# Attention phase: output projection moved from the shared fill bank to the rotating PSUM bank pairs, with its own semaphores and schedule

A Trainium2 kernel in raw Bass, reviewed for correctness before it was run.

## The reference

~~~python
import numpy as np
import jax
import jax.numpy as jnp
def _softmax(x, axis=-1):
    return jax.nn.softmax(x, axis=axis)
def _gelu(x):
    return jax.nn.gelu(x, approximate=True)
def _silu(x):
    return jax.nn.silu(x)
def _sigmoid(x):
    return jax.nn.sigmoid(x)
def _layernorm(x, axis=-1, eps=1e-05):
    m = jnp.mean(x, axis=axis, keepdims=True)
    v = jnp.var(x, axis=axis, keepdims=True)
    return (x - m) / jnp.sqrt(v + eps)
def _scatter_add(tgt, idx, src, axis=0):
    return tgt.at[idx].add(src)
def _segment_sum(src, seg, n):
    return jax.ops.segment_sum(src, seg, n)
kernel_name = 'mk_hybrid_d1_jaxref_r4_d2869d'
def setup_inputs(seed: int=0):
    np.random.seed(seed)
    _w = jnp.asarray
    def _L0_attn_a_setup():
        import jax, jax.numpy as jnp
        import numpy as np
        NUM_HEADS = 16
        CHUNK = 64
        RMS_EPS = 1.1920928955078125e-07
        def _forward(x, w_in, w_out):
            B, S, D = x.shape
            H, hd, C = (NUM_HEADS, D // NUM_HEADS, CHUNK)
            proj = x @ w_in.T
            q, k, v, a, g = jnp.split(proj, 5, axis=-1)
            rs = lambda t: t.reshape(B, S, H, hd)
            q, k, v, a, g = map(rs, (q, k, v, a, g))
            q = q * jax.lax.rsqrt(jnp.mean(q * q, axis=-1, keepdims=True) + RMS_EPS)
            k = jnp.tanh(k)
            a = jnp.clip(jax.nn.sigmoid(a + 2.0), 0.6, 0.9995)
            u = k * v
            NC = S // C
            a_r = a.reshape(B, NC, C, H, hd).transpose(1, 0, 2, 3, 4)
            u_r = u.reshape(B, NC, C, H, hd).transpose(1, 0, 2, 3, 4)
            def step(state, au):
                a_c, u_c = au
                prefix = jnp.cumprod(a_c, axis=1)
                acc = jnp.cumsum(u_c / jnp.maximum(prefix, 1e-06), axis=1)
                states = prefix * (state[:, None] + acc)
                return (states[:, -1], states)
            state0 = jnp.zeros((B, H, hd), dtype=jnp.float32)
            _, mem = jax.lax.scan(step, state0, (a_r, u_r))
            memory = mem.transpose(1, 0, 2, 3, 4).reshape(B, S, H, hd)
            gate = jax.nn.sigmoid(g)
            y = gate * (q * memory) + (1.0 - gate) * v
            return y.reshape(B, S, D) @ w_out.T
        key = jax.random.key(seed)
        k1, k2, k3 = jax.random.split(key, 3)
        B, S, D = (2, 1024, 512)
        x = jax.random.normal(k1, (B, S, D), dtype=jnp.float32)
        w_in = jax.random.normal(k2, (5 * D, D), dtype=jnp.float32) * 0.02
        w_out = jax.random.normal(k3, (D, D), dtype=jnp.float32) * 0.02
        return {'x': x, 'w_in': w_in, 'w_out': w_out}
    _L0_attn_a_in = _L0_attn_a_setup()
    def _L0_attn_b_setup():
        import jax, jax.numpy as jnp
        import numpy as np
        H = 16
        def _split_heads(x, h):
            B, T, D = x.shape
            return x.reshape(B, T, h, D // h).transpose(0, 2, 1, 3)
        key = jax.random.key(seed)
        ks = jax.random.split(key, 7)
        B, T, D = (2, 512, 512)
        s = 0.02
        return {'x': jax.random.normal(ks[0], (B, T, D), dtype=jnp.float32), 'Wq1': jax.random.normal(ks[1], (D, D), dtype=jnp.float32) * s, 'Wq2': jax.random.normal(ks[2], (D, D), dtype=jnp.float32) * s, 'Wk': jax.random.normal(ks[3], (D, D), dtype=jnp.float32) * s, 'Wv': jax.random.normal(ks[4], (D, D), dtype=jnp.float32) * s, 'Wlam': jax.random.normal(ks[5], (D, H), dtype=jnp.float32) * s, 'Wo': jax.random.normal(ks[6], (D, D), dtype=jnp.float32) * s}
    _L0_attn_b_in = _L0_attn_b_setup()
    def _L0_ffn_setup():
        import jax, jax.numpy as jnp
        import numpy as np
        GROUP_SIZE = 64
        def ternary_quant(w_fp32, g=GROUP_SIZE):
            w = w_fp32.astype(jnp.bfloat16)
            w_g = w.reshape(-1, g)
            scale = jnp.clip(jnp.mean(jnp.abs(w_g), axis=-1, keepdims=True), 1e-08, None)
            q = jnp.clip(jnp.round(w_g / scale), -1, 1)
            w_hat = (q * scale).reshape(w.shape)
            return w + jax.lax.stop_gradient(w_hat - w)
        def rms_norm(x):
            eps = jnp.finfo(x.dtype).eps.astype(jnp.float32)
            xf = x.astype(jnp.float32)
            inv = jax.lax.rsqrt(jnp.mean(xf * xf, axis=-1, keepdims=True) + eps)
            return (xf * inv).astype(x.dtype)
        key = jax.random.key(seed)
        k1, k2, k3 = jax.random.split(key, 3)
        B, S, D = (2, 512, 512)
        H = 4 * D
        x = jax.random.normal(k1, (B, S, D), dtype=jnp.float32).astype(jnp.bfloat16)
        w_gate_up = jax.random.normal(k2, (2 * H, D), dtype=jnp.float32) * 0.02
        w_proj = jax.random.normal(k3, (D, H), dtype=jnp.float32) * 0.02
        return {'x': x, 'w_gate_up': w_gate_up, 'w_proj': w_proj}
    _L0_ffn_in = _L0_ffn_setup()
    _d = {'L0_attn_a_x': _L0_attn_a_in['x'], 'L0_attn_a_w_in': _L0_attn_a_in['w_in'], 'L0_attn_a_w_out': _L0_attn_a_in['w_out'], 'L0_attn_b_Wq1': _L0_attn_b_in['Wq1'], 'L0_attn_b_Wq2': _L0_attn_b_in['Wq2'], 'L0_attn_b_Wk': _L0_attn_b_in['Wk'], 'L0_attn_b_Wv': _L0_attn_b_in['Wv'], 'L0_attn_b_Wlam': _L0_attn_b_in['Wlam'], 'L0_attn_b_Wo': _L0_attn_b_in['Wo'], 'L0_ffn_w_gate_up': _L0_ffn_in['w_gate_up'], 'L0_ffn_w_proj': _L0_ffn_in['w_proj']}
    _x0 = _d['L0_attn_a_x']
    _d['L0_attn_a_x'] = jax.random.normal(jax.random.fold_in(jax.random.key(seed), 1), (2, 1024, 512), dtype=_x0.dtype)
    del _x0
    return _d
def reference(L0_attn_a_x, L0_attn_a_w_in, L0_attn_a_w_out, L0_attn_b_Wq1, L0_attn_b_Wq2, L0_attn_b_Wk, L0_attn_b_Wv, L0_attn_b_Wlam, L0_attn_b_Wo, L0_ffn_w_gate_up, L0_ffn_w_proj):
    def _L0_attn_a_ref(x, w_in, w_out):
        import jax, jax.numpy as jnp
        import numpy as np
        NUM_HEADS = 16
        CHUNK = 64
        RMS_EPS = 1.1920928955078125e-07
        def _forward(x, w_in, w_out):
            B, S, D = x.shape
            H, hd, C = (NUM_HEADS, D // NUM_HEADS, CHUNK)
            proj = x @ w_in.T
            q, k, v, a, g = jnp.split(proj, 5, axis=-1)
            rs = lambda t: t.reshape(B, S, H, hd)
            q, k, v, a, g = map(rs, (q, k, v, a, g))
            q = q * jax.lax.rsqrt(jnp.mean(q * q, axis=-1, keepdims=True) + RMS_EPS)
            k = jnp.tanh(k)
            a = jnp.clip(jax.nn.sigmoid(a + 2.0), 0.6, 0.9995)
            u = k * v
            NC = S // C
            a_r = a.reshape(B, NC, C, H, hd).transpose(1, 0, 2, 3, 4)
            u_r = u.reshape(B, NC, C, H, hd).transpose(1, 0, 2, 3, 4)
            def step(state, au):
                a_c, u_c = au
                prefix = jnp.cumprod(a_c, axis=1)
                acc = jnp.cumsum(u_c / jnp.maximum(prefix, 1e-06), axis=1)
                states = prefix * (state[:, None] + acc)
                return (states[:, -1], states)
            state0 = jnp.zeros((B, H, hd), dtype=jnp.float32)
            _, mem = jax.lax.scan(step, state0, (a_r, u_r))
            memory = mem.transpose(1, 0, 2, 3, 4).reshape(B, S, H, hd)
            gate = jax.nn.sigmoid(g)
            y = gate * (q * memory) + (1.0 - gate) * v
            return y.reshape(B, S, D) @ w_out.T
        return _forward(x, w_in, w_out)
    def _L0_attn_b_ref(x, Wq1, Wq2, Wk, Wv, Wlam, Wo):
        import jax, jax.numpy as jnp
        import numpy as np
        H = 16
        def _split_heads(x, h):
            B, T, D = x.shape
            return x.reshape(B, T, h, D // h).transpose(0, 2, 1, 3)
        B, T, D = x.shape
        d = D // H
        q1 = _split_heads(x @ Wq1, H)
        q2 = _split_heads(x @ Wq2, H)
        k = _split_heads(x @ Wk, H)
        v = _split_heads(x @ Wv, H)
        q = jnp.concatenate([q1, q2], axis=1)
        k2 = jnp.repeat(k, 2, axis=1)
        v2 = jnp.repeat(v, 2, axis=1)
        scale = 1.0 / jnp.sqrt(jnp.asarray(d, dtype=x.dtype))
        scores = jnp.einsum('bhqd,bhkd->bhqk', q, k2) * scale
        causal = jnp.tril(jnp.ones((T, T), dtype=bool))
        scores = jnp.where(causal, scores, jnp.finfo(scores.dtype).min)
        p = jax.nn.softmax(scores, axis=-1)
        y = jnp.einsum('bhqk,bhkd->bhqd', p, v2)
        y1, y2 = (y[:, :H], y[:, H:])
        lam = jax.nn.sigmoid(x @ Wlam).transpose(0, 2, 1)[..., None]
        y = y1 - lam * y2
        y = y.transpose(0, 2, 1, 3).reshape(B, T, D)
        return y @ Wo
    def _L0_ffn_ref(x, w_gate_up, w_proj):
        import jax, jax.numpy as jnp
        import numpy as np
        GROUP_SIZE = 64
        def ternary_quant(w_fp32, g=GROUP_SIZE):
            w = w_fp32.astype(jnp.bfloat16)
            w_g = w.reshape(-1, g)
            scale = jnp.clip(jnp.mean(jnp.abs(w_g), axis=-1, keepdims=True), 1e-08, None)
            q = jnp.clip(jnp.round(w_g / scale), -1, 1)
            w_hat = (q * scale).reshape(w.shape)
            return w + jax.lax.stop_gradient(w_hat - w)
        def rms_norm(x):
            eps = jnp.finfo(x.dtype).eps.astype(jnp.float32)
            xf = x.astype(jnp.float32)
            inv = jax.lax.rsqrt(jnp.mean(xf * xf, axis=-1, keepdims=True) + eps)
            return (xf * inv).astype(x.dtype)
        wq_gu = ternary_quant(w_gate_up)
        gu = jnp.einsum('bsd,hd->bsh', x, wq_gu)
        gate, up = jnp.split(gu, 2, axis=-1)
        h = jax.nn.silu(gate) * up
        hn = rms_norm(h)
        wq_p = ternary_quant(w_proj)
        return jnp.einsum('bsh,dh->bsd', hn, wq_p)
    x = L0_attn_a_x
    x = x + _L0_attn_a_ref(_layernorm(x, axis=-1), L0_attn_a_w_in, L0_attn_a_w_out)
    x = x + _L0_ffn_ref(_layernorm(x, axis=-1), L0_ffn_w_gate_up, L0_ffn_w_proj)
    x = x + _L0_attn_b_ref(_layernorm(x, axis=-1), L0_attn_b_Wq1, L0_attn_b_Wq2, L0_attn_b_Wk, L0_attn_b_Wv, L0_attn_b_Wlam, L0_attn_b_Wo)
    x = x + _L0_ffn_ref(_layernorm(x, axis=-1), L0_ffn_w_gate_up, L0_ffn_w_proj)
    return x
_drawn_inputs = setup_inputs
def setup_inputs(seed=0):
    import zlib
    import numpy as np
    out = dict(_drawn_inputs(seed))
    spreads = {}
    factors = {'L0_attn_b_Wq1': 8.0,
     'L0_attn_b_Wq2': 8.0,
     'L0_attn_b_Wk': 8.0,
     'L0_attn_b_Wv': 3.486,
     'L0_attn_b_Wlam': 8.0,
     'L0_attn_b_Wo': 3.527}
    for name, (base, spread) in spreads.items():
        noise = np.random.default_rng([zlib.crc32(name.encode()), seed]).standard_normal(out[name].shape)
        drawn = base * np.exp(spread * noise) if base else spread * noise
        out[name] = jnp.asarray(drawn.astype(out[name].dtype))
    for name, factor in factors.items():
        out[name] = (out[name] * factor).astype(out[name].dtype)
    return out
~~~

## The kernel before

This version passed the check below.

Parts that the change does not touch are left out, as marked.

~~~python
from contextlib import ExitStack
import concourse.bass as bass
from concourse import mybir
F32 = mybir.dt.float32
F32R = mybir.dt.float32r
BF16 = mybir.dt.bfloat16
F16 = mybir.dt.float16
ALU = mybir.AluOpType
ACT = mybir.ActivationFunctionType
AX = mybir.AxisListType
ds = bass.ds
P = 128
D = 512
NB, S = 2, 1024
NT = NB * S
BLK = 512
NBLK = NT // BLK
TPB = BLK // P
KT = D // P
HEADS, HD = 16, 32
CH = 64
NCH = BLK // CH
HID = 4 * D
MT = HID // P
GROUP = 64
FLOOR = 1e-6
LN_EPS = 1e-5
RMS_EPS = 1.1920928955078125e-07
UP = 1024.0
# ... lines 30 to 40 left out
class Norm:
    def __init__(self, nc, ctx, tag, core, rows=None):
        sem = lambda n: ctx.enter_context(nc.semaphore(f"{tag}_{n}"))
        sb = lambda n, w, dt=F32: ctx.enter_context(nc.sbuf_tensor(f"{tag}_{n}", [P, w], dt))
# ... lines 45 to 52 left out
    def dve(self, v, blk, turn, split):
# ... lines 54 to 69 left out
        for t in range(TPB):
            if t >= 2:
                eng.wait_ge(self.turned, turn * TPB + t - 1)
            eng.tensor_scalar(self.rows[t % 2][:, :], x[:, ds(blk * (TPB * D) + t * D, D)],
                              self.mv[:, 2 * t:2 * t + 1], self.inv[:, t:t + 1],
                              ALU.subtract, ALU.mult).then_inc(self.rows_ready, 1)
        if split:
            for t in range(TPB):
                eng.wait_ge(self.high_stored, turn * TPB + t + 1)
                eng.tensor_tensor(self.half(blk, 1, t), self.bank(t), self.half(blk, 0, t),
                                  ALU.subtract).then_inc(self.stored, 1)
    def half(self, blk, which, t):
        h = self.core["hT16"]
        return h[:, ds(blk * (2 * KT * BLK) + which * KT * BLK, KT * BLK)].rearrange(
            "p (k t) -> p k t", k=KT)[:, :, t * P:(t + 1) * P]
    def bank(self, t):
        return self.core["norm_banks"][t % 2][:, :].rearrange("p (k t) -> p k t", k=KT)
    def act(self, eng, blk, turn, split):
        eng.wait_ge(self.var_ready, turn + 1)
        eng.activation(self.root[:, :], self.var[:, :], ACT.Sqrt).then_inc(self.root_ready, 1)
        for t in range(TPB):
            eng.wait_ge(self.turned, turn * TPB + t + 1)
            if split:
                eng.activation(self.half(blk, 0, t), self.bank(t), ACT.Copy).then_inc(self.high_stored, 1)
            else:
                h = self.core["hT"][:, ds(blk * (KT * BLK), KT * BLK)].rearrange(
# ... lines 96 to 106 left out
def phase_start(nc, core, x_in):
    with ExitStack() as ctx:
        sem = lambda n: ctx.enter_context(nc.semaphore(n))
# ... lines 110 to 120 left out
        def _(pool):
# ... lines 122 to 126 left out
            pool.affine_select(out=core["ident"][:, :], in_=core["ident"][:, :], compare_op=ALU.not_equal,
                               fill=1.0, base=0, pattern=[[-1, P]], channel_multiplier=1).then_inc(const_ready, 1)
        @block.vector
        def _(dve):
# ... lines 131 to 159 left out
COL = {n: i * D for i, n in enumerate(("q", "k", "v", "a", "g"))}
PROJ = ("k", "v", "a", "q", "g")
def phase_gated(nc, core, w_inT, w_outT, w_guT, w_pT):
    with ExitStack() as ctx:
        sem = lambda n: ctx.enter_context(nc.semaphore("a_" + n))
        sb = lambda n, w, dt=F32: ctx.enter_context(nc.sbuf_tensor("a_" + n, [P, w], dt))
# ... lines 166 to 191 left out
        NQ = 3
        QB = KT * NQ
        block = ctx.enter_context(nc.Block())
        W = core["W"]
        @block.sync
        def _(sp):
# ... lines 198 to 201 left out
            sp.dma_start(wout[:, :].rearrange("p (k n) -> p k n", k=KT),
                         w_outT.rearrange("(k p) n -> p k n", p=P)).then_inc(wo_loaded, 16)
            with sp.Fori(0, NBLK) as i:
                for c in range(KT):
                    for j in range(NQ):
# ... lines 207 to 210 left out
                        else:
                            src = w_pT[ds(i * (KT * P) + c * P, P), :]
                        sp.dma_start(stage[:, :], src).then_inc(piece_loaded, 16)
        @block.tensor
        def _(pe):
            def output(i):
                pe.wait_ge(wo_loaded, 16)
                pe.wait_ge(y_ready, i * KT + KT)
                for t in range(TPB):
                    if t >= 2:
                        pe.wait_ge(out_added, i * TPB + t - 1)
                    for k in range(KT):
                        last = pe.matmul(bank[6 + t % 2][:, :], yT[:, k * BLK + t * P:k * BLK + (t + 1) * P],
                                         wout[:, k * D:(k + 1) * D], start=(k == 0), stop=(k == KT - 1))
                    last.then_inc(out_done, 1)
            def project(i, first):
                for c in range(KT):
                    for j, name in enumerate(PROJ):
# ... lines 229 to 240 left out
                        if 1 <= j <= NQ:
# ... lines 242 to 244 left out
                            pe.matmul(bank[5][:, :], core["groupones"][:, :], wabs[m % 2][:, :], start=True,
                                      stop=True).then_inc(group_summed, 1)
                        if j == 1 and c == 1 and not first:
                            norm.pe(pe, i - 1)
                        if j == 4:
                            pe.wait_ge(evac, i * (6 * KT) + 4 + 6 * c + 5)
                            pe.wait_ge(rms_root, i * KT + c + 1)
                            pe.matmul(bank[4][:, :], core["headones"][:, :], qq[:, :], start=True,
                                      stop=True).then_inc(rms_summed, 1)
                    if c == 0 and not first:
                        output(i - 1)
# ... lines 256 to 258 left out
            output(NBLK - 1)
            pe.wait_ge(out_added, NBLK * TPB)
            norm.pe(pe, NBLK - 1)
        @block.scalar
        def _(act):
# ... lines 264 to 273 left out
            def turn(i, first):
                for c in range(KT):
# ... lines 276 to 281 left out
                    act.wait_ge(k_used, i * KT + c + 1)
                    act.activation(k_sb[:, :], src, ACT.Tanh).then_inc(evac, 1)
                    src = take(1)
                    act.wait_ge(tile_used, i * KT + c + 1)
                    act.activation(v_sb[c % 2][:, :], src, ACT.Copy).then_inc(evac, 1)
                    if c == 1 and not first:
                        norm.act(act, i - 1, i - 1, True)
                    piece(i, c * NQ + 1)
                    src = take(2)
                    act.wait_ge(a_used, i * KT + c + 1)
                    act.activation(a_sb[:, :], src, ACT.Sigmoid, bias=core["two"][:, 0:1]).then_inc(evac, 1)
                    src = take(3)
                    act.wait_ge(qq_used, i * KT + c + 1)
                    act.activation(q_sb[:, :], src, ACT.Copy).then_inc(evac, 1)
                    act.activation(qq[:, :], src, ACT.Square).then_inc(evac, 1)
                    piece(i, c * NQ + 2)
                    src = take(4)
                    act.activation(g_sb[c % 2][:, :], src, ACT.Sigmoid).then_inc(evac, 1)
                    act.wait_ge(rms_summed, i * KT + c + 1)
                    act.activation(root[:, :], bank[4][:, :], ACT.Sqrt, bias=core["eps"][:, 0:1],
# ... lines 302 to 307 left out
        def _(pool):
            pool.sem_inc(made, 2)
            with pool.Fori(0, NBLK) as i:
                p = Steps(pool, gp, per=3 * QB, turn=i)
                for c in range(KT):
                    for j in range(NQ):
# ... lines 314 to 325 left out
                        else:
                            dst = W[:, ds(i * (KT * D) + (KT * 2 * HID + c * D), D)]
                        pool.tensor_tensor(dst, wb[n % 2][:, :], s, ALU.add).then_inc(made, 1)
                assert p.k == p.per
        @block.vector
        def _(dve):
# ... lines 332 to 337 left out
            v.settle()
            def finish(v, i):
                for t in range(TPB):
                    dve.wait_ge(out_done, i * TPB + t + 1)
                    xt = core["x"][:, ds(i * (TPB * D) + t * D, D)]
                    v.did(dve.tensor_tensor(xt, xt, bank[6 + t % 2][:, :], ALU.add))
# ... lines 344 to 416 left out
def phase_ffn(nc, core, tag, out):
    with ExitStack() as ctx:
        sem = lambda n: ctx.enter_context(nc.semaphore(f"{tag}_{n}"))
        sb = lambda n, w, dt=F32: ctx.enter_context(nc.sbuf_tensor(f"{tag}_{n}", [P, w], dt))
# ... lines 421 to 437 left out
        def _(pe):
# ... lines 439 to 445 left out
            def normalised(j):
                if norm:
                    pe.wait_ge(norm.stored, j * TPB + TPB)
            def up(i, before=None):
                for m in range(MT):
                    g, u = bank[m % 2 * 2], bank[m % 2 * 2 + 1]
# ... lines 452 to 467 left out
            def sum_squares(i):
                pe.wait_ge(sq_added, i * MT + MT)
                pe.wait_ge(hidden, i * MT + MT + 2)
                pe.matmul(bank[2][:, :], core["ones"][:, :], acc[:, :], start=True, stop=True).then_inc(summed, 1)
            def finish(j, following=None):
                if out is not None:
                    pe.wait_ge(down_loaded, 16)
# ... lines 475 to 501 left out
        def square(act, i, m):
            act.wait_ge(hidden, i * MT + m + 3)
            act.wait_ge(sq_added, i * MT + m - 1) if m >= 2 else None
            act.activation(sq[m % 2][:, :], h[:, m * BLK:(m + 1) * BLK], ACT.Square).then_inc(squared, 1)
        @block.scalar
# ... lines 507 to 556 left out
        def _(dve):
            dve.sem_inc(added, TPB)
            def finish(v, j):
                for t in range(TPB):
                    dve.wait_ge(down, j * TPB + TPB + t + 1)
# ... lines 562 to 567 left out
            def add_square(i, m):
# ... lines 569 to 571 left out
                else:
                    dve.wait_ge(sq_added, i * MT + m)
                    dve.tensor_tensor(acc[:, :], acc[:, :], sq[m % 2][:, :], ALU.add).then_inc(sq_added, 1)
            def gated_unit(i, m):
                dve.wait_ge(gated, i * MT + m + 1)
# ... lines 577 to 585 left out
            def low_half(i, m):
                a, b = m * BLK, (m + 1) * BLK
                dve.wait_ge(high, i * MT + m + 1)
                dve.tensor_tensor(lo[:, a:b], h[:, a:b], hi[:, a:b], ALU.subtract).then_inc(low, 1)
            def halves(v, i):
                invert(v, i)
# ... lines 592 to 647 left out
CQ = S // BLK
QT = S // P
HPT = P // HD
HT = HEADS // HPT
SCALE = 1.0 / HD ** 0.5
TURNS = NB * HT
UNITS = 2 * TURNS
STEPS = [(c, kt) for c in range(CQ) for kt in range(TPB * (c + 1))]
NS = len(STEPS)
ROWS = [(0, 0), (1, 0), (2, 0), (3, 0), (4, 0), (4, 1), (5, 0), (5, 1), (6, 0), (6, 1), (7, 0), (7, 1)]
NR = len(ROWS)
assert NR == NS
LEAD = NR + 2
HEAD_AT = [0, 2, 1, 3]
CHUNK_LAST = [max(s for s in range(NS) if STEPS[s][0] == c) for c in range(CQ)]
def step_width(s):
    c, kt = STEPS[s]
    return max(kt * P - c * BLK, 0)
PARTS = {"k": KT, "q": KT, "v": KT}
FIRST_HALF = {(0, 0): "k0", (2, 0): "den1", (2, 1): "k1", (5, 0): "den0", (5, 1): "q0", (7, 1): "q1",
              (9, 1): "out4", (10, 0): "out5", (10, 1): "neg0", (11, 0): "out6", (11, 1): "out7"}
SECOND_HALF = {(0, 0): "q0", (2, 0): "den1", (2, 1): "q1", (5, 0): "den0", (5, 1): "v0", (7, 1): "v1",
               (9, 1): "out0", (10, 0): "out1", (10, 1): "neg0", (11, 0): "out2", (11, 1): "out3"}
NORM_AT = {(3, 0): 0, (4, 0): 1, (6, 0): 2, (7, 0): 3}
INVERT_AT = {3: (1, 0), 4: (1, 1), 6: (0, 0), 7: (0, 1)}
TAKE_AT = {5: 1, 8: 0}
def job_from(u, i, place):
    r, w = divmod(u, 2)
    name = (SECOND_HALF if w else FIRST_HALF).get((i, place), "none0")
    kind, n, last = name[:-1], int(name[-1]), r == TURNS - 1
    if last and (i, place) in NORM_AT:
        return ("norm", w, NORM_AT[i, place])
    if kind == "k" and not last:
        return ("k", r + 1, n)
    if kind == "q" and not last:
        return ("q", r + 1, w, n)
    if kind == "den" and u >= n:
        return ("den", u - n, n)
    if kind == "out" and r + w:
        return ("out", r - 1 + w, n)
    if kind == "neg" and u + 1 < UNITS:
        return ("neg", u + 1)
    if kind == "v" and r // 2 + 1 < TURNS // 2:
        return ("v", r // 2 + 1, 2 * (r % 2) + n)
    return None
PROLOGUE = [("k", 0, 0), ("k", 0, 1), ("q", 0, 0, 0), ("q", 0, 0, 1),
            ("lam", 0), ("lam", 1), ("lam", 2), ("lam", 3), ("q", 0, 1, 0), ("q", 0, 1, 1), ("v", 0, 0), ("v", 0, 1),
            ("neg", 0), ("v", 0, 2), ("v", 0, 3)]
PROLOGUE_BANKS = [0, 1, 2, 3] + [7, 6] * 5 + [7]
PROLOGUE_AFTER_ROW = {0: [4], 2: [5], 3: [6], 5: [7], 6: [8], 7: [9], 9: [10], 11: [11, 12, 13], 13: [14]}
EPILOGUE = [("den", UNITS - 1, 1)] + [("out", TURNS - 1, t) for t in range(TPB, QT)]
EPILOGUE_BANKS = [7, 0, 1, 2, 3]
PLACES = [(u, i, place) for u in range(UNITS) for i in range(NS) for place in range(2)]
PART_AT, ENDING, STEADY = {}, {}, []
for _n, _at in enumerate(PLACES):
    _job = job_from(*_at)
    if _job:
        STEADY.append(_job)
        _parts = PARTS.get(_job[0], 1)
        for _part in range(_parts):
            assert PLACES[_n + _part] not in PART_AT, (_job, PLACES[_n + _part])
            PART_AT[PLACES[_n + _part]] = (_job, _part)
        ENDING[PLACES[_n + _parts - 1]] = _job
JOBS = PROLOGUE + STEADY + EPILOGUE
JOB_BANK = PROLOGUE_BANKS + [7] * len(STEADY) + EPILOGUE_BANKS
NTH = {job: n for n, job in enumerate(JOBS)}
assert len(NTH) == len(JOBS) == len(JOB_BANK)
ON_DVE = [job[0] in ("out", "norm") for job in JOBS]
FREED_BY_DVE = [sum(ON_DVE[:n + 1]) for n in range(len(JOBS))]
FREED_BY_ACT = [n + 1 - FREED_BY_DVE[n] for n in range(len(JOBS))]
LAST_ON_BANK = [max([m for m in range(n) if JOB_BANK[m] == JOB_BANK[n]], default=None) for n in range(len(JOBS))]
def row_in(u, i):
    n = u * NS + i + LEAD
    return divmod(n, NR) if n < UNITS * NR else None
PAIR_USES = [("row", *divmod(n, NR), a) for n in range(LEAD) for a in range(2)]
for _u in range(UNITS):
    for _i in range(NS):
        PAIR_USES += [("score", _u, _i, a) for a in range(2)]
        if row_in(_u, _i):
            PAIR_USES += [("row", *row_in(_u, _i), a) for a in range(2)]
PAIR_NTH = {use: n for n, use in enumerate(PAIR_USES)}
def summed_by(u, s):
    return sum(1 for t in range(NS) if STEPS[t][1]) * u + sum(1 for t in range(s + 1) if STEPS[t][1])
def phase_attention(nc, core, wq1, wq2, wk, wv, wlam, wo):
    with ExitStack() as ctx:
        sem = lambda n: ctx.enter_context(nc.semaphore("b_" + n))
        sb = lambda n, w, dt=F32: ctx.enter_context(nc.sbuf_tensor("b_" + n, [P, w], dt))
        wk_sl = [sb(f"wk{i}", KT * P) for i in range(2)]
        wq_sl = [[sb(f"wq{w}{i}", KT * P) for i in range(2)] for w in range(2)]
        wo_sl = [sb(f"wo{i}", D) for i in range(2)]
# ... lines 738 to 752 left out
        lam_dram = nc.dram_tensor("lam_rows", [HEADS, NT], F32).ap()
        wk_loaded, wo_loaded = [sem(f"wk_loaded{i}") for i in range(2)], [sem(f"wo_loaded{i}") for i in range(2)]
        wq_loaded = [[sem(f"wq_loaded{w}{i}") for i in range(2)] for w in range(2)]
        wv_loaded, lam_loaded = sem("wv_loaded"), sem("lam_loaded")
        lam_kept, lamT_loaded = sem("lam_kept"), sem("lamT_loaded")
        filled, fill_copied, fill_added = sem("filled"), sem("fill_copied"), sem("fill_added")
        row_done, row_max, neg_ready, bias_ready = (
            sem("row_done"), sem("row_max"), sem("neg_ready"), sem("bias_ready"))
        scored, exped, weighed, summed = sem("scored"), sem("exped"), sem("weighed"), sem("summed")
        y_copied, y_ready = sem("y_copied"), sem("y_ready")
        turn_ready, high_kept = sem("turn_ready"), sem("high_kept")
        early_var, early_root = sem("early_var"), sem("early_root")
        e_stats, e_mv = sb("e_stats", CQ * TPB * 6), sb("e_mv", CQ * TPB * 2)
        e_var, e_root, e_inv = (sb(n, CQ * TPB) for n in ("e_var", "e_root", "e_inv"))
        vec, nvec, const_ready, pconst = sem("s_vec"), sem("s_nvec"), sem("const_ready"), sem("pconst")
        norm = Norm(nc, ctx, "n2", core, rows=y_part)
        early_rows = [sb(f"early_rows{i}", D) for i in range(2)]
        bank, x, hT = core["banks"], core["x"], core["hT"]
        block = ctx.enter_context(nc.Block())
        def strip(tile, j, lo, hi):
            return tile[j * HD:(j + 1) * HD, lo:hi]
        def heads(tile):
            return tile[:, :].rearrange("p (j q) -> p j q", j=HPT)
        def pair_banks(use):
            at = PAIR_NTH[use] % 3 * 2
            return core["psum"][:, at * BLK:(at + 2) * BLK].rearrange("p (j q) -> p j q", j=2)
# ... lines 779 to 784 left out
        def _(sp):
            def by_rows(w, h):
                return w.rearrange("(k p) n -> p k n", p=P)[:, :, h * P:(h + 1) * P]
            def key_weights(r):
                sp.dma_start(wk_sl[r % 2][:, :].rearrange("p (k n) -> p k n", k=KT),
                             by_rows(wk, r % HT)).then_inc(wk_loaded[r % 2], 16)
            def query_weights(r, w):
                dst = wq_sl[w][r % 2][:, :].rearrange("p (k n) -> p k n", k=KT)
                src = by_rows((wq1, wq2)[w], r % HT)
                for j in range(HPT):
                    sp.dma_start(dst[:, :, j * HD:(j + 1) * HD],
                                 src[:, :, HEAD_AT[j] * HD:(HEAD_AT[j] + 1) * HD]).then_inc(wq_loaded[w][r % 2], 16)
            def out_weights(r):
                sp.dma_start(wo_sl[r % 2][:, :], wo[r % HT * P:(r % HT + 1) * P, :]).then_inc(
                    wo_loaded[r % 2], 16)
            key_weights(0)
# ... lines 801 to 811 left out
            for b in range(NB):
                sp.wait_ge(fill_copied, FREED_BY_ACT[NTH[("lam", b * CQ + CQ - 1)]])
                sp.dma_start(lam_dram[:, b * S:(b + 1) * S], yT[b][0:HEADS, :]).then_inc(lam_kept, 16)
            sp.wait_ge(lam_kept, 16 * NB)
            for r in range(TURNS):
                if r + 2 < TURNS:
                    sp.wait_ge(filled, NTH[("q", r, 1, 1)] + 1)
                    key_weights(r + 2)
                    for w in range(2):
                        query_weights(r + 2, w)
                if r:
                    sp.wait_ge(y_ready, 4 * r)
                b, h = divmod(r, HT)
                for hh in range(HPT):
                    sp.dma_start(lamT[hh * HD:(hh + 1) * HD, :],
                                 lam_dram[h * HPT + hh:h * HPT + hh + 1, b * S:(b + 1) * S].to_broadcast([HD, S])
                                 ).then_inc(lamT_loaded, 16)
                if 2 <= r + 1 < TURNS:
                    sp.wait_ge(fill_added, FREED_BY_DVE[NTH[("out", r - 1, QT - 1)]])
                    out_weights(r + 1)
        @block.tensor
        def _(pe):
            def free(n):
                m = LAST_ON_BANK[n]
                if m is not None:
                    if ON_DVE[m]:
                        pe.wait_ge(fill_added, FREED_BY_DVE[m])
                    else:
                        pe.wait_ge(fill_copied, FREED_BY_ACT[m])
            def project(weights, r, c, k, to):
                at = ((r // HT * CQ + c) * KT + k) * BLK
                return pe.matmul(to, weights[:, k * P:(k + 1) * P], hT[:, at:at + BLK],
                                 start=(k == 0), stop=(k == KT - 1))
            def fill(job, part):
# ... lines 846 to 876 left out
                    _, u, c = job
                    pe.wait_ge(summed, summed_by(u, CHUNK_LAST[c]))
                    for j in range(HPT):
                        rows = slice(HEAD_AT[j] * HD, (HEAD_AT[j] + 1) * HD)
                        last = pe.matmul(to[rows, :], core["ones"][:, 0:HD], heads(total[(u * CQ + c) % 2])[:, j],
                                         start=True, stop=True)
                elif kind == "neg":
                    pe.wait_ge(neg_ready, job[1] + 1)
                    last = pe.transpose(to[:, 0:P], neg2[:, :], core["ident"][:, :])
                elif kind == "out":
                    _, r, t = job
                    if t == 0:
                        pe.wait_ge(wo_loaded[r % 2], 16 * (r // 2 + 1))
                    pe.wait_ge(y_ready, 4 * r + 3 + t // TPB)
                    last = pe.matmul(to, yT[r % 2][:, t * P:(t + 1) * P], wo_sl[r % 2][:, :], start=True, stop=True)
                else:
                    _, blk, t = job
                    pe.wait_ge(turn_ready, blk * TPB + t + 1)
                    for k in range(KT):
                        last = pe.transpose(to[:, k * P:(k + 1) * P], early_rows[t % 2][:, k * P:(k + 1) * P],
                                            core["ident"][:, :])
                if part == PARTS.get(kind, 1) - 1:
                    last.then_inc(filled, 1)
            def fill_all(job):
                for part in range(PARTS.get(job[0], 1)):
                    fill(job, part)
            def take_pair(use):
                n = PAIR_NTH[use]
                if n >= 3:
                    kind, u, s, a = PAIR_USES[n - 3]
                    if kind == "row":
                        pe.wait_ge(row_max, (u * NR + s) * 2 + a + 1)
                    else:
                        pe.wait_ge(exped, (u * NS + s) * 2 + a + 1)
                return pair_banks(use)
            def row(u, n):
                qt, kc = ROWS[n]
                r, w = divmod(u, 2)
                if n == 0:
                    pe.wait_ge(fill_copied, FREED_BY_ACT[NTH[("q", r, w, CQ - 1)]])
                hi = min((kc + 1) * BLK, (qt + 1) * P)
                width, diagonal = hi - kc * BLK, kc == qt // TPB
# ... lines 919 to 921 left out
                                     strip(kT[w][r % 2], j, kc * BLK, hi), start=True, stop=not diagonal)
                    if j % 2 and not diagonal:
                        last.then_inc(row_done, 1)
                if diagonal:
                    for j in range(HPT):
                        last = pe.matmul(to[j // 2][:, j % 2, width - P:width], later_key[:, :], ident_b[:, :],
                                         start=False, stop=True)
                        if j % 2:
                            last.then_inc(row_done, 1)
            def scores(u, s):
                c, kt = STEPS[s]
                r, w = divmod(u, 2)
                off, diagonal = step_width(s), kt >= TPB * c
                to = [take_pair(("score", u, s, a)) for a in range(2)]
                for j in range(HPT):
                    pe.matmul(to[j // 2][:, j % 2, off:BLK], strip(kT[w][r % 2], j, kt * P, (kt + 1) * P),
                              strip(qT[w][r % 2], j, c * BLK + off, (c + 1) * BLK), start=True, stop=False)
                if kt == 0:
                    pe.wait_ge(bias_ready, u * CQ + c + 1)
# ... lines 941 to 953 left out
            def weigh(u, s):
# ... lines 955 to 960 left out
                if first and c == 0 and w == 0 and r % 2 == 0:
                    pe.wait_ge(fill_copied, FREED_BY_ACT[NTH[("v", r // 2, 3)]])
                for j in range(HPT):
                    pe.wait_ge(exped, (u * NS + s) * 2 + j // 2 + 1)
# ... lines 965 to 972 left out
            for n in range(LEAD):
                row(*divmod(n, NR))
                for job in PROLOGUE_AFTER_ROW.get(n, []):
                    fill_all(PROLOGUE[job])
            for u in range(UNITS):
                for i in range(NS):
                    scores(u, i)
                    if u * NS + i:
                        weigh(*divmod(u * NS + i - 1, NS))
                    if (u, i, 0) in PART_AT:
                        fill(*PART_AT[u, i, 0])
                    if row_in(u, i):
                        row(*row_in(u, i))
                    if (u, i, 1) in PART_AT:
                        fill(*PART_AT[u, i, 1])
            weigh(UNITS - 1, NS - 1)
            for job in EPILOGUE:
                fill_all(job)
            pe.wait_ge(y_copied, UNITS * CQ)
            pe.wait_ge(fill_copied, FREED_BY_ACT[-1])
            for turn in range(CQ):
                norm.pe(pe, turn)
                pe.wait_ge(norm.stored, turn * TPB + TPB)
        @block.scalar
        def _(act):
            def copy_out(job):
                n, kind = NTH[job], job[0]
                src = bank[JOB_BANK[n]]
                if ON_DVE[n]:
                    if kind == "norm":
                        act.wait_ge(filled, n + 1)
                        act.activation(norm.half(job[1], 0, job[2]), src.rearrange("p (k t) -> p k t", k=KT),
                                       ACT.Copy).then_inc(high_kept, 1)
                    return
                act.wait_ge(filled, n + 1)
                if kind == "k":
                    _, r, c = job
# ... lines 1010 to 1024 left out
                elif kind == "den":
                    _, u, c = job
                    k = u * CQ + c
                    if k >= 2:
                        act.wait_ge(y_ready, k - 1)
                    last = act.activation(rden[k % 2][:, :], src, ACT.Copy)
                else:
# ... lines 1032 to 1035 left out
            def weigh_out(u, c):
                k = u * CQ + c
                act.wait_ge(weighed, u * NS + CHUNK_LAST[c] + 1)
                if k >= 2:
                    act.wait_ge(y_ready, k - 1)
                act.activation(y_part[k % 2][:, :], bank[6][:, :], ACT.Copy).then_inc(y_copied, 1)
            def exps(u, s):
                c, kt = STEPS[s]
                off, g = step_width(s), u * NS + s
                if kt == 0:
                    if u:
                        act.wait_ge(filled, NTH[("den", u - 1, c)] + 1)
                elif summed_by(u, s) > 2:
                    act.wait_ge(summed, summed_by(u, s) - 2)
# ... lines 1050 to 1075 left out
        def _(pool):
            pool.memset(mask[:, :], 0.0).then_inc(pconst, 1)
            pool.wait_ge(pconst, 1)
            pool.affine_select(out=mask[:, :], in_=mask[:, :], compare_op=ALU.is_ge,
                               fill=-3e38, base=0, pattern=[[1, P]], channel_multiplier=-1).then_inc(pconst, 1)
            def spread(u):
                pool.wait_ge(fill_copied, FREED_BY_ACT[NTH[("neg", u)]])
                for c in range(CQ):
                    pool.tensor_tensor(
# ... lines 1085 to 1088 left out
            def add_up(u, s):
# ... lines 1090 to 1096 left out
                acc = heads(total[(u * CQ + c) % 2])[:, :, off:BLK]
                pool.tensor_tensor(acc, acc, held(u, s)[:, :, off:BLK], ALU.add).then_inc(summed, 1)
            pool.wait_ge(const_ready, 1)
            spread(0)
# ... lines 1101 to 1107 left out
        def _(dve):
# ... lines 1109 to 1120 left out
            def row(u, n):
                qt, kc = ROWS[n]
                width = min(BLK, (qt + 1) * P - kc * BLK)
                for a in range(2):
                    dve.wait_ge(row_done, (u * NR + n) * 2 + a + 1)
                    dve.tensor_reduce(
                        maxima[u % 2][:, :].rearrange("p (h q c) -> p h q c", h=HPT, q=QT)[:, 2 * a:2 * a + 2, qt, kc],
                        pair_banks(("row", u, n, a))[:, :, 0:width], AX.X, ALU.max).then_inc(row_max, 1)
            def negate(u):
                dve.wait_ge(row_max, (u + 1) * 2 * NR)
                if u:
                    dve.wait_ge(filled, NTH[("neg", u - 1)] + 1)
                part_of = neg2[:, :].rearrange("p (h n q) -> p n h q", h=HPT, n=4)
                r_of = rounded[:, :].rearrange("p (h q) -> p h q", h=HPT)
# ... lines 1135 to 1142 left out
                dve.sem_inc(neg_ready, 1)
            def invert(u, c, half):
                k = u * CQ + c
                if half == 0:
                    dve.wait_ge(fill_copied, FREED_BY_ACT[NTH[("den", u, c)]])
                for q in (2 * half, 2 * half + 1):
                    cols = slice(q * P, (q + 1) * P)
# ... lines 1150 to 1159 left out
                v.did(dve.tensor_tensor(part if w else yc, part, rden[k % 2][:, :], ALU.mult))
                v.settle()
                if w:
                    v.did(dve.tensor_tensor(part, part, lamT[:, c * BLK:(c + 1) * BLK], ALU.mult))
                    v.settle()
                    v.did(dve.tensor_tensor(yc, yc, part, ALU.subtract))
                    v.settle()
                dve.sem_inc(y_ready, 1)
            def finish(job):
                n, kind = NTH[job], job[0]
                src = bank[JOB_BANK[n]]
                if kind == "out":
                    _, r, t = job
                    b, h = divmod(r, HT)
                    if h:
                        dve.wait_ge(fill_added, FREED_BY_DVE[NTH[("out", r - 1, t)]])
                    dve.wait_ge(filled, n + 1)
                    xt = x[:, (b * QT + t) * D:(b * QT + t + 1) * D]
                    dve.tensor_tensor(xt, xt, src, ALU.add).then_inc(fill_added, 1)
                else:
                    _, blk, t = job
                    dve.wait_ge(high_kept, blk * TPB + t + 1)
                    dve.tensor_tensor(norm.half(blk, 1, t), src.rearrange("p (k t) -> p k t", k=KT),
                                      norm.half(blk, 0, t), ALU.subtract).then_inc(fill_added, 1)
            def early_stats(part):
                if part == 0:
                    dve.wait_ge(fill_added, FREED_BY_DVE[NTH[("out", HT - 1, QT - 1)]])
                for t in (2 * part, 2 * part + 1):
                    v.did(dve.bn_stats(e_stats[:, 6 * t:6 * t + 6], x[:, t * D:(t + 1) * D]))
                if part == QT // 2 - 1:
                    v.settle()
                    for t in range(QT):
                        v.did(dve.bn_aggr(e_mv[:, 2 * t:2 * t + 2], e_stats[:, 6 * t:6 * t + 6]))
                    v.settle()
                    v.did(dve.tensor_scalar(e_var[:, :], e_mv[:, 1:2 * QT:2], LN_EPS, 1.0 / (UP * UP),
                                            ALU.add, ALU.mult))
                    v.settle()
                    dve.sem_inc(early_var, 1)
            def early_turn(blk, t):
                n = blk * TPB + t
                if n == 0:
# ... lines 1201 to 1203 left out
                if n >= 2:
                    dve.wait_ge(filled, NTH[("norm", *divmod(n - 2, TPB))] + 1)
                dve.tensor_scalar(early_rows[t % 2][:, :], x[:, n * D:(n + 1) * D], e_mv[:, 2 * n:2 * n + 1],
                                  e_inv[:, n:n + 1], ALU.subtract, ALU.mult).then_inc(turn_ready, 1)
            for n in range(LEAD):
                if n == NR:
                    negate(0)
                row(*divmod(n, NR))
            for u in range(UNITS):
                for i in range(NS):
                    if i == NS - 2 and u + 1 < UNITS:
                        negate(u + 1)
                    if (u, i, 0) in ENDING and ON_DVE[NTH[ENDING[u, i, 0]]]:
                        finish(ENDING[u, i, 0])
                    if row_in(u, i):
                        row(*row_in(u, i))
                    if (u, i, 1) in ENDING and ON_DVE[NTH[ENDING[u, i, 1]]]:
                        finish(ENDING[u, i, 1])
                    if i in INVERT_AT:
                        c, half = INVERT_AT[i]
                        if u >= c:
                            invert(u - c, c, half)
                    if i in TAKE_AT and u >= TAKE_AT[i]:
                        take(u - TAKE_AT[i], TAKE_AT[i])
                    if u == UNITS - 3 and i < QT // 2:
                        early_stats(i)
                    if u >= UNITS - 2 and (i + 1, 0) in NORM_AT:
                        early_turn(u - UNITS + 2, NORM_AT[i + 1, 0])
            for half in range(2):
                invert(UNITS - 1, 1, half)
            take(UNITS - 1, 1)
            for job in EPILOGUE:
                if ON_DVE[NTH[job]]:
                    finish(job)
            dve.wait_ge(fill_added, FREED_BY_DVE[-1])
            nper = 10
            for turn in range(CQ):
                nv = Steps(dve, nvec, per=nper, turn=turn)
                norm.dve(nv, CQ + turn, turn, True)
def build(nc, x, w_inT, w_outT, wq1, wq2, wk, wv, wlam, wo, w_guT, w_pT, out, upto=4):
    nc.disable_value_cache = True
    with ExitStack() as ctx:
        sb = lambda n, w, dt=F32: ctx.enter_context(nc.sbuf_tensor(n, [P, w], dt))
        core = {
# ... lines 1248 to 1253 left out
        core["psum"] = ctx.enter_context(nc.psum_tensor("psum", [P, 8 * BLK], F32))
# ... lines 1255 to 1258 left out
        core["W_dram"] = nc.dram_tensor("ternary", wide, BF16).ap()
        if upto >= 1:
            with nc.sbuf_tensor("W", wide, BF16) as core["W"]:
# ... lines 1262 to 1266 left out
        if upto >= 4:
            with nc.sbuf_tensor("W2", wide, BF16) as core["W"]:
                phase_ffn(nc, core, "f2", out)
        else:
            with nc.semaphore("dbg") as s, nc.Block() as block:
# ... lines 1272 to 1289 left out
def kernel(**inputs):
# ... lines 1291 to 1296 left out
    args = [nc.dram_tensor(n, v.shape, _mybir.dt.from_np(v.dtype), kind="ExternalInput").ap()
            for n, v in arrays.items()]
    out = nc.dram_tensor("out", (NT, D), F32, kind="ExternalOutput").ap()
# ... lines 1300 to 1303 left out
~~~

## The change

The output projection used to run as eight single-bank fill jobs per turn, queued through PSUM bank 7 behind the other fills, except the last turn's final four, which ran on banks 0 to 3. It now runs as four two-tile matmul groups per turn on the three rotating bank pairs that scores and row maxima already share. VectorE then adds 1024 columns to `x` in one instruction. New semaphores `out_done` and `out_added` replace the `filled`/`fill_added` counts for this work, which leaves `fill_added` to the early norm jobs alone.

~~~diff
--- before.py
+++ after.py
@@ -663,12 +663,13 @@
 def step_width(s):
     c, kt = STEPS[s]
     return max(kt * P - c * BLK, 0)
 PARTS = {"k": KT, "q": KT, "v": KT}
-FIRST_HALF = {(0, 0): "k0", (2, 0): "den1", (2, 1): "k1", (5, 0): "den0", (5, 1): "q0", (7, 1): "q1",
-              (9, 1): "out4", (10, 0): "out5", (10, 1): "neg0", (11, 0): "out6", (11, 1): "out7"}
+FIRST_HALF = {(0, 0): "k0", (2, 0): "den1", (2, 1): "k1", (5, 0): "den0", (5, 1): "q0", (7, 1): "q1", (10, 1): "neg0"}
 SECOND_HALF = {(0, 0): "q0", (2, 0): "den1", (2, 1): "q1", (5, 0): "den0", (5, 1): "v0", (7, 1): "v1",
-               (9, 1): "out0", (10, 0): "out1", (10, 1): "neg0", (11, 0): "out2", (11, 1): "out3"}
+               (10, 1): "neg0"}
+OUT_AT = [{9: 2, 11: 3}, {10: 0, 11: 1}]
+FILL_BEFORE_ROWS = tuple(range(12))
 NORM_AT = {(3, 0): 0, (4, 0): 1, (6, 0): 2, (7, 0): 3}
 INVERT_AT = {3: (1, 0), 4: (1, 1), 6: (0, 0), 7: (0, 1)}
 TAKE_AT = {5: 1, 8: 0}
 def job_from(u, i, place):
@@ -682,10 +683,8 @@
     if kind == "q" and not last:
         return ("q", r + 1, w, n)
     if kind == "den" and u >= n:
         return ("den", u - n, n)
-    if kind == "out" and r + w:
-        return ("out", r - 1 + w, n)
     if kind == "neg" and u + 1 < UNITS:
         return ("neg", u + 1)
     if kind == "v" and r // 2 + 1 < TURNS // 2:
         return ("v", r // 2 + 1, 2 * (r % 2) + n)
@@ -694,10 +693,10 @@
             ("lam", 0), ("lam", 1), ("lam", 2), ("lam", 3), ("q", 0, 1, 0), ("q", 0, 1, 1), ("v", 0, 0), ("v", 0, 1),
             ("neg", 0), ("v", 0, 2), ("v", 0, 3)]
 PROLOGUE_BANKS = [0, 1, 2, 3] + [7, 6] * 5 + [7]
 PROLOGUE_AFTER_ROW = {0: [4], 2: [5], 3: [6], 5: [7], 6: [8], 7: [9], 9: [10], 11: [11, 12, 13], 13: [14]}
-EPILOGUE = [("den", UNITS - 1, 1)] + [("out", TURNS - 1, t) for t in range(TPB, QT)]
-EPILOGUE_BANKS = [7, 0, 1, 2, 3]
+EPILOGUE = [("den", UNITS - 1, 1)]
+EPILOGUE_BANKS = [7]
 PLACES = [(u, i, place) for u in range(UNITS) for i in range(NS) for place in range(2)]
 PART_AT, ENDING, STEADY = {}, {}, []
 for _n, _at in enumerate(PLACES):
     _job = job_from(*_at)
@@ -711,21 +710,28 @@
 JOBS = PROLOGUE + STEADY + EPILOGUE
 JOB_BANK = PROLOGUE_BANKS + [7] * len(STEADY) + EPILOGUE_BANKS
 NTH = {job: n for n, job in enumerate(JOBS)}
 assert len(NTH) == len(JOBS) == len(JOB_BANK)
-ON_DVE = [job[0] in ("out", "norm") for job in JOBS]
+ON_DVE = [job[0] == "norm" for job in JOBS]
 FREED_BY_DVE = [sum(ON_DVE[:n + 1]) for n in range(len(JOBS))]
 FREED_BY_ACT = [n + 1 - FREED_BY_DVE[n] for n in range(len(JOBS))]
 LAST_ON_BANK = [max([m for m in range(n) if JOB_BANK[m] == JOB_BANK[n]], default=None) for n in range(len(JOBS))]
 def row_in(u, i):
     n = u * NS + i + LEAD
     return divmod(n, NR) if n < UNITS * NR else None
+def out_in(u, i):
+    r, w = divmod(u, 2)
+    return (r - 1 + w, OUT_AT[w][i]) if i in OUT_AT[w] and r + w else None
+OUTS = [(r, two) for r in range(TURNS) for two in range(QT // 2)]
 PAIR_USES = [("row", *divmod(n, NR), a) for n in range(LEAD) for a in range(2)]
 for _u in range(UNITS):
     for _i in range(NS):
         PAIR_USES += [("score", _u, _i, a) for a in range(2)]
         if row_in(_u, _i):
             PAIR_USES += [("row", *row_in(_u, _i), a) for a in range(2)]
+        if out_in(_u, _i):
+            PAIR_USES.append(("out", *out_in(_u, _i), 0))
+PAIR_USES += [("out", TURNS - 1, two, 0) for two in (2, 3)]
 PAIR_NTH = {use: n for n, use in enumerate(PAIR_USES)}
 def summed_by(u, s):
     return sum(1 for t in range(NS) if STEPS[t][1]) * u + sum(1 for t in range(s + 1) if STEPS[t][1])
 def phase_attention(nc, core, wq1, wq2, wk, wv, wlam, wo):
@@ -759,8 +765,9 @@
         row_done, row_max, neg_ready, bias_ready = (
             sem("row_done"), sem("row_max"), sem("neg_ready"), sem("bias_ready"))
         scored, exped, weighed, summed = sem("scored"), sem("exped"), sem("weighed"), sem("summed")
         y_copied, y_ready = sem("y_copied"), sem("y_ready")
+        out_done, out_added = sem("out_done"), sem("out_added")
         turn_ready, high_kept = sem("turn_ready"), sem("high_kept")
         early_var, early_root = sem("early_var"), sem("early_root")
         e_stats, e_mv = sb("e_stats", CQ * TPB * 6), sb("e_mv", CQ * TPB * 2)
         e_var, e_root, e_inv = (sb(n, CQ * TPB) for n in ("e_var", "e_root", "e_inv"))
@@ -826,9 +833,9 @@
                     sp.dma_start(lamT[hh * HD:(hh + 1) * HD, :],
                                  lam_dram[h * HPT + hh:h * HPT + hh + 1, b * S:(b + 1) * S].to_broadcast([HD, S])
                                  ).then_inc(lamT_loaded, 16)
                 if 2 <= r + 1 < TURNS:
-                    sp.wait_ge(fill_added, FREED_BY_DVE[NTH[("out", r - 1, QT - 1)]])
+                    sp.wait_ge(out_added, OUTS.index((r, 0)))
                     out_weights(r + 1)
         @block.tensor
         def _(pe):
             def free(n):
@@ -882,14 +889,8 @@
                                          start=True, stop=True)
                 elif kind == "neg":
                     pe.wait_ge(neg_ready, job[1] + 1)
                     last = pe.transpose(to[:, 0:P], neg2[:, :], core["ident"][:, :])
-                elif kind == "out":
-                    _, r, t = job
-                    if t == 0:
-                        pe.wait_ge(wo_loaded[r % 2], 16 * (r // 2 + 1))
-                    pe.wait_ge(y_ready, 4 * r + 3 + t // TPB)
-                    last = pe.matmul(to, yT[r % 2][:, t * P:(t + 1) * P], wo_sl[r % 2][:, :], start=True, stop=True)
                 else:
                     _, blk, t = job
                     pe.wait_ge(turn_ready, blk * TPB + t + 1)
                     for k in range(KT):
@@ -905,8 +906,10 @@
                 if n >= 3:
                     kind, u, s, a = PAIR_USES[n - 3]
                     if kind == "row":
                         pe.wait_ge(row_max, (u * NR + s) * 2 + a + 1)
+                    elif kind == "out":
+                        pe.wait_ge(out_added, OUTS.index((u, s)) + 1)
                     else:
                         pe.wait_ge(exped, (u * NS + s) * 2 + a + 1)
                 return pair_banks(use)
             def row(u, n):
@@ -927,8 +930,18 @@
                         last = pe.matmul(to[j // 2][:, j % 2, width - P:width], later_key[:, :], ident_b[:, :],
                                          start=False, stop=True)
                         if j % 2:
                             last.then_inc(row_done, 1)
+            def output(r, two):
+                to = take_pair(("out", r, two, 0))
+                if two == 0:
+                    pe.wait_ge(wo_loaded[r % 2], 16 * (r // 2 + 1))
+                pe.wait_ge(y_ready, 4 * r + 3 + two // 2)
+                for j in range(2):
+                    t = 2 * two + j
+                    last = pe.matmul(to[:, j], yT[r % 2][:, t * P:(t + 1) * P], wo_sl[r % 2][:, :],
+                                     start=True, stop=True)
+                last.then_inc(out_done, 1)
             def scores(u, s):
                 c, kt = STEPS[s]
                 r, w = divmod(u, 2)
                 off, diagonal = step_width(s), kt >= TPB * c
@@ -978,19 +991,26 @@
                 for i in range(NS):
                     scores(u, i)
                     if u * NS + i:
                         weigh(*divmod(u * NS + i - 1, NS))
-                    if (u, i, 0) in PART_AT:
+                    if i in FILL_BEFORE_ROWS and (u, i, 0) in PART_AT:
                         fill(*PART_AT[u, i, 0])
                     if row_in(u, i):
                         row(*row_in(u, i))
+                    if i not in FILL_BEFORE_ROWS and (u, i, 0) in PART_AT:
+                        fill(*PART_AT[u, i, 0])
                     if (u, i, 1) in PART_AT:
                         fill(*PART_AT[u, i, 1])
+                    if out_in(u, i):
+                        output(*out_in(u, i))
             weigh(UNITS - 1, NS - 1)
             for job in EPILOGUE:
                 fill_all(job)
+            for two in (2, 3):
+                output(TURNS - 1, two)
             pe.wait_ge(y_copied, UNITS * CQ)
             pe.wait_ge(fill_copied, FREED_BY_ACT[-1])
+            pe.wait_ge(fill_added, FREED_BY_DVE[-1])
             for turn in range(CQ):
                 norm.pe(pe, turn)
                 pe.wait_ge(norm.stored, turn * TPB + TPB)
         @block.scalar
@@ -1165,26 +1185,25 @@
                     v.did(dve.tensor_tensor(yc, yc, part, ALU.subtract))
                     v.settle()
                 dve.sem_inc(y_ready, 1)
             def finish(job):
-                n, kind = NTH[job], job[0]
+                n = NTH[job]
                 src = bank[JOB_BANK[n]]
-                if kind == "out":
-                    _, r, t = job
-                    b, h = divmod(r, HT)
-                    if h:
-                        dve.wait_ge(fill_added, FREED_BY_DVE[NTH[("out", r - 1, t)]])
-                    dve.wait_ge(filled, n + 1)
-                    xt = x[:, (b * QT + t) * D:(b * QT + t + 1) * D]
-                    dve.tensor_tensor(xt, xt, src, ALU.add).then_inc(fill_added, 1)
-                else:
-                    _, blk, t = job
-                    dve.wait_ge(high_kept, blk * TPB + t + 1)
-                    dve.tensor_tensor(norm.half(blk, 1, t), src.rearrange("p (k t) -> p k t", k=KT),
-                                      norm.half(blk, 0, t), ALU.subtract).then_inc(fill_added, 1)
+                _, blk, t = job
+                dve.wait_ge(high_kept, blk * TPB + t + 1)
+                dve.tensor_tensor(norm.half(blk, 1, t), src.rearrange("p (k t) -> p k t", k=KT),
+                                  norm.half(blk, 0, t), ALU.subtract).then_inc(fill_added, 1)
+            def add_out(r, two):
+                n, (b, h) = OUTS.index((r, two)), divmod(r, HT)
+                if h:
+                    dve.wait_ge(out_added, n + 1 - QT // 2)
+                dve.wait_ge(out_done, n + 1)
+                at = (b * QT + 2 * two) * D
+                xt = x[:, at:at + 2 * D].rearrange("p (j d) -> p j d", j=2)
+                dve.tensor_tensor(xt, xt, pair_banks(("out", r, two, 0)), ALU.add).then_inc(out_added, 1)
             def early_stats(part):
                 if part == 0:
-                    dve.wait_ge(fill_added, FREED_BY_DVE[NTH[("out", HT - 1, QT - 1)]])
+                    dve.wait_ge(out_added, OUTS.index((HT, 0)))
                 for t in (2 * part, 2 * part + 1):
                     v.did(dve.bn_stats(e_stats[:, 6 * t:6 * t + 6], x[:, t * D:(t + 1) * D]))
                 if part == QT // 2 - 1:
                     v.settle()
@@ -1212,14 +1231,15 @@
             for u in range(UNITS):
                 for i in range(NS):
                     if i == NS - 2 and u + 1 < UNITS:
                         negate(u + 1)
-                    if (u, i, 0) in ENDING and ON_DVE[NTH[ENDING[u, i, 0]]]:
-                        finish(ENDING[u, i, 0])
                     if row_in(u, i):
                         row(*row_in(u, i))
-                    if (u, i, 1) in ENDING and ON_DVE[NTH[ENDING[u, i, 1]]]:
-                        finish(ENDING[u, i, 1])
+                    for place in range(2):
+                        if (u, i, place) in ENDING and ON_DVE[NTH[ENDING[u, i, place]]]:
+                            finish(ENDING[u, i, place])
+                    if out_in(u, i):
+                        add_out(*out_in(u, i))
                     if i in INVERT_AT:
                         c, half = INVERT_AT[i]
                         if u >= c:
                             invert(u - c, c, half)
@@ -1231,12 +1251,11 @@
                         early_turn(u - UNITS + 2, NORM_AT[i + 1, 0])
             for half in range(2):
                 invert(UNITS - 1, 1, half)
             take(UNITS - 1, 1)
-            for job in EPILOGUE:
-                if ON_DVE[NTH[job]]:
-                    finish(job)
-            dve.wait_ge(fill_added, FREED_BY_DVE[-1])
+            for two in (2, 3):
+                add_out(TURNS - 1, two)
+            dve.wait_ge(out_added, len(OUTS))
             nper = 10
             for turn in range(CQ):
                 nv = Steps(dve, nvec, per=nper, turn=turn)
                 norm.dve(nv, CQ + turn, turn, True)
~~~

## The check

The check is the build for the chip, then a run in the instruction-level simulator with its race detector on. The run must end, and the outputs must be finite and agree with the reference within bounds. The ways it can end:

A. it passes
B. a data race: two accesses to the same memory (SBUF, PSUM or DRAM) that nothing orders, a PSUM bank conflict among them
C. a semaphore race: a wait that different increments can meet, or an increment or clear that is not ordered with a wait and can change what the wait sees
D. deadlock or hang: instructions wait on each other for ever, whether the build finds the cycle, the simulator stops, or the run times out
E. NaN or inf turns up in an output or on the way
F. wrong values: finite, but they differ from the reference by more than the check allows
G. a read of memory that was never written or still holds another tile's data, or an access out of bounds
H. the build refuses the kernel: no space, an operand or instruction that the hardware rules do not allow, or a check of the builder such as low-precision accumulation
I. the chip stops the program with an error

## The review, before the run

Constants used: UNITS 16, NS = NR = 12, TURNS 8, QT 8, LEAD 14. There are three bank pairs, on banks 0 to 5.

**Pair rotation, the riskiest part.** `take_pair` makes use n wait for the consumer of use n-3. This is sound only if PE issues uses in the order of `PAIR_USES`. PE runs `scores`, `weigh`, fill, `row`, fill, `output`; the list appends score, row, out, and ends with (7,2), (7,3). The two agree.

With rows present, a step that holds an out is s0 s1 r0 r1 o.
- `o` waits for s1 of its own step (`exped`).
- The next s0 and s1 wait for r0 and r1 (`row_max`).
- The next r0 waits for `o` (`out_added`), and the next r1 waits for its own s0.

Each of these is signalled by work already issued. ACT's exps of step i needs the scores of step i and earlier work, all ahead of `output` on PE.

**Tail without rows.** `row_in` ends at (14,9).
- s0(14,11) waits for the out of (14,9).
- s0(15,1) waits for the out of (14,11).
- o(15,11) waits for the out of (15,10).
- The two final outs wait for s0 and s1 of (15,11).

In all three out cases DVE reaches `add_out` without needing later PE work.

**`OUT_AT` against `y_ready`.** `output(r, 0)` needs 4r+3, which `take(2r+1, 0)` gives at DVE step (2r+1, 8); PE issues it at (2r+1, 10). `output(r, 2)` needs 4r+4, given at (2r+2, 5) and used at (2r+2, 9). The last pair needs 32. PE fills the final den before it, so `invert` and `take(15, 1)` can run.

**DVE order.** At i = 10 `negate(u+1)` runs first. It needs rows of unit u+1, the last of which ran at (u, 9). The neg fill on PE precedes `output(u, 10)`, so no cycle forms. Moving `finish` after `row` affects only norm jobs in units 14 and 15. PE issues the norm fill before the row, and the next fill on bank 7 waits for `fill_added` from the previous step.

**Counts.** `OUTS` has 32 entries in issue order, and `out_done` and `out_added` each rise once per entry, from one engine each.
- SP waits for `OUTS.index((r, 0))` = 4r, so all outs of r-1 are finished before `wo_sl[(r+1) % 2]` is overwritten.
- `early_stats` waits for 16, which is all of batch 0.
- The `x` read-after-write wait `n + 1 - QT // 2` is the add of the same tiles one turn earlier.
- `FREED_BY_DVE[-1]` is 8, matching eight norm finishes.

**`yT` reuse.** `take(2r, 0)` overwrites the buffer of turn r-2. DVE ran `add_out(r-2, 3)`, which waited for `out_done`, at (2r-2, 11), before `take` at (2r, 8).

**PSUM and operands.** Each matmul writes `to[:, j]`, a full 512-column fp32 bank, with start and stop set. The Trainium skill's PSUM page limits one matmul to one bank, and this holds. `add_out` has one PSUM input and one SBUF input. Both APs are [128, 2, 512], and `at + 2 * D` stays within the 8192 columns of `x`. A single increment on the second matmul follows the pattern that `row` already uses over two banks.

**End of phase.** PE waits for `y_copied`, `fill_copied` and now `fill_added` before `norm.pe`. DVE waits for all 32 adds before the final norm reads `x`. The epilogue den on bank 7 waits for the last norm finish through `free`.

**Resources and numerics.** The change adds no SBUF and two semaphores. Products and the order of additions into `x` are unchanged. `FILL_BEFORE_ROWS` covers all twelve steps, so fill placement on PE is as before.

**Least trust.** The interplay of the new `out_added` waits in `take_pair` with the parts of ACT's loop not shown deserves the least trust. A leftover lookup of an "out" job in unshown code would stop the build. However, r1 of each step already waited for that step's exps before the place-1 fills, so the working ACT order must already run exps first. The new wait adds only its second half.

Chances: A 90%, B 3%, C 1%, D 3%, E 0.5%, F 1%, G 0.5%, H 1%, I 0%.

Forecast: A.

## The result

The version passed the check. It also gave the right result on a Trainium2 chip.

## Why

The run ended, the race detector stayed silent, the values agreed, and a Trainium2 chip gave the right result. No earlier try is shown. The account below is read from the code, and each slip named in it is not run.

**Reuse of the bank pairs.** The projection now takes a pair through `take_pair(("out", r, two, 0))`, so every pair use from the fourth on waits for the consumer of the use three places before it. In a step with rows the order on PE is s0, s1, r0, r1, o, as in `PAIR_USES`.
- `o` waits for s1 of its own step through `exped`.
- The next step's r0 waits for `o` through `pe.wait_ge(out_added, OUTS.index((u, s)) + 1)`. That count is met only when VectorE has finished its add from the pair.
- In the tail, s0(14,11), s0(15,1) and o(15,11) wait in the same way for the outs of (14,9), (14,11) and (15,10).

The new `elif kind == "out":` branch is essential. Without it an out entry would fall to the `exped` branch with a turn number in the place of a unit. For (6,2) that wait would be 149, while `exped` is in the 350s by unit 14, step 9. The wait would pass at once, and PE could overwrite sums that VectorE was still reading. Dropping the `+ 1` would have a similar effect, one entry short.

**Inputs of the projection.** `pe.wait_ge(y_ready, 4 * r + 3 + two // 2)` matches the order of `take`: the third signal of a turn completes chunk 0, the fourth completes chunk 1. Pairs 0 and 1 cover row tiles 0 to 3, pairs 2 and 3 cover tiles 4 to 7. Without `two // 2`, the two calls `output(TURNS - 1, two)` at the end would have no wait that orders them after `take(UNITS - 1, 1)`.

**Weights.** `sp.wait_ge(out_added, OUTS.index((r, 0)))` waits for 4r adds, which are all the outs of turns 0 to r-1. Slot `(r + 1) % 2` was last read by turn r-1, so its matmuls are over. A count of 4r-1 would leave the last pair unprotected.

**Adds into `x`.** `dve.wait_ge(out_added, n + 1 - QT // 2)` waits until entry n-4 has finished, the add into the same two tiles one turn before. The Trainium skill's page "VectorE: DVE Perf Modes" says that order on the engine alone does not make such a read safe. `early_stats` waits for 16, all of batch 0, and the last norm waits for `len(OUTS)`, 32.

**No circular wait.** On VectorE, `add_out` stands after `row` of its step. On PE, `output` stands after that same row and after the place-1 fill. So VectorE waits in `add_out` for a matmul that PE issues without needing anything VectorE does later. At step 10 `negate(u + 1)` comes first on VectorE. It needs rows issued up to (u, 9), which PE has passed, and PE's neg fill precedes its `output`.

**Completion.** One `last.then_inc(out_done, 1)` covers two matmuls. The Trainium skill's page "TensorE: Matmul & The Clock Gate" says matmuls complete in program order, so the second one's increment vouches for both. Each writes its own 512-column bank.

**Parts that change little.** `FILL_BEFORE_ROWS` holds all twelve steps, so the `not in` branch never runs. PE's added wait on `fill_added` is already implied: the last job on bank 7 before the closing den is the norm job (1, 3), and `free`, whose call is in a part left out, waits for its eighth increment.

**Not settled.** ACT's main loop is left out, so its order of `exps` and `copy_out` is known to fit only because the run ended. The results do not show which waits are strictly needed, nor whether the new schedule is faster.

## On a chip

The check counts a PSUM bank conflict among the data races, and none was found. The Trainium skill's page "PSUM — Partial Sum Buffer" says that on silicon two engines on one bank and quadrant at once raise an error: the run completes with an error status, and colliding reads mostly get wrong data. The waits in the code keep the pairs apart, and the chip run gave the right result. Nothing shown gives its time.

## The review in hindsight

The forecast was right. The deciding step was the pair rotation: "`take_pair` makes use n wait for the consumer of use n-3", worked through for steps with rows and then for the tail, where rows stop at (14,9). With the check that `OUTS` is in issue order, this closed the race over the pairs; ruling out a deadlock also took the review's parts on `y_ready` and on DVE order.

Two places were thinner. "In all three out cases DVE reaches `add_out` without needing later PE work" was stated there without the waits behind it. For (14,11) the one to check is `negate(15)`, which needs `row_max` 384, and its last row is issued at (14,9); the review gives this in general form under "DVE order". The wait PE gained, "now `fill_added`", was listed beside the remark that the epilogue den "waits for the last norm finish through `free`", without drawing the conclusion that the new wait is then already met. Neither affects the conclusion.

The doubt about ACT was handled soundly for steps with rows: r1 already waited for the first half of the same step's exps, so the new wait could add only the second half.

## What to carry to other kernels

When work moves from one rotation of PSUM banks to another, write out the order of uses in the steady state and again where one kind of use has ended, and check that each use waits for the consumer of the one that last held its banks. Check that every kind of use has its own wait branch with the right semaphore and count, because a count taken from another numbering can be met at once. Then follow the old semaphore's other readers, such as weight reloads, statistics and the end of the phase, and recount each against the new one.
